# A change to a kernel

A Trainium2 kernel in raw Bass. Each change is traced through the code before it is run; then its result is given, and at the end why.

## The inputs

From the reference program:

~~~python
kernel_name = 'mk_seq_preln_d2_jaxref_r4_711fb6'
~~~

The reference program's inputs, by name, type and shape:

~~~text
L0_attn_x: float32 [4, 1024, 256]
L0_attn_W_attn: float32 [256, 768]
L0_attn_b_attn: float32 [768]
L0_attn_W_proj: float32 [256, 256]
L0_attn_b_proj: float32 [256]
L0_ffn_wqkv: float32 [2, 256, 1536]
L0_ffn_q_scale: float32 [2, 64]
L0_ffn_k_scale: float32 [2, 64]
L0_ffn_wo: float32 [2, 512, 256]
L0_ffn_ln_g: float32 [2, 256]
L0_ffn_ln_b: float32 [2, 256]
L0_ffn_w1: float32 [2, 256, 1364]
L0_ffn_b1: float32 [2, 1364]
L0_ffn_w2: float32 [2, 682, 256]
L0_ffn_b2: float32 [2, 256]
L1_attn_W_in: float32 [256, 1024]
L1_attn_conv_w: float32 [4, 512]
L1_attn_conv_b: float32 [512]
L1_attn_W_x: float32 [512, 48]
L1_attn_W_dt: float32 [16, 512]
L1_attn_b_dt: float32 [512]
L1_attn_A_log: float32 [512, 16]
L1_attn_D: float32 [512]
L1_attn_W_out: float32 [512, 256]
L1_ffn_w_router: float32 [256, 32]
L1_ffn_w_gate: float32 [32, 256, 256]
L1_ffn_w_up: float32 [32, 256, 256]
L1_ffn_w_down: float32 [32, 256, 256]
~~~

## The kernel

This version passes the check below. Parts that the changes do not touch are left out, as marked.

~~~python
from contextlib import ExitStack
from itertools import accumulate
import numpy as np
import concourse.bass as bass
from concourse import mybir
from concourse.alu_op_type import AluOpType as ALU
ACT = mybir.ActivationFunctionType
AX = mybir.AxisListType
F32 = mybir.dt.float32
BF16 = mybir.dt.bfloat16
I32 = mybir.dt.int32
U32 = mybir.dt.uint32
P = 128
SEQS, SEQ, DIM = 4, 1024, 256
TOKENS = SEQS * SEQ
TILES = TOKENS // P
CHUNK = 512
# ... lines 18 to 25 left out
NEG = -1e30
class Count:
    def __init__(self, sem, n, unroll=2, ahead=2):
        self.sem, self.n, self.unroll, self.ahead = sem, n, unroll, ahead
# ... lines 30 to 35 left out
class Transfers:
# ... lines 37 to 39 left out
        for sem in self.sems:
            eng.sem_inc(sem, self.n)
    def done(self, i, u, k=None):
        return self.sems[u], i * self.n + (self.n + (self.n if k is None else 16 * k))
    def before(self, i, u):
        return self.sems[u], i * self.n + self.n
class Pool_:
# ... lines 47 to 52 left out
    def sb(self, name, shape, dt=F32):
        return self.ctx.enter_context(self.nc.sbuf_tensor(f"{self.tag}_{name}", shape, dt))
    def ps(self, name, shape, dt=F32):
        return self.ctx.enter_context(self.nc.psum_tensor(f"{self.tag}_{name}", shape, dt))
    def sem(self, name):
        self.sems.append(self.nc.alloc_semaphore(f"{self.tag}_{name}"))
        return self.sems[-1]
    def transfers(self, name, n=1):
        return Transfers(self.sem(name + "_even"), self.sem(name + "_odd"), n)
    def count(self, name, n, unroll=2, ahead=2):
        return Count(self.sem(name), n, unroll, ahead)
# ... lines 64 to 94 left out
        self.sp, self.passed = sp, passed
    def wait_ge(self, sem, value):
        self.sp.wait_ge(sem, value)
        self.sp.sem_inc(self.passed, 1)
# ... lines 99 to 128 left out
def phase_qkv(nc, T):
    with ExitStack() as ctx:
# ... lines 131 to 133 left out
        ident = a.sb("ident", [P, P])
# ... lines 135 to 160 left out
        turned = a.sem("turned")
# ... lines 162 to 172 left out
        def reached(eng, sem, value):
            if value > 0:
                eng.wait_ge(sem, value)
# ... lines 176 to 296 left out
        def _(pe):
            def turn(c):
                pe.wait_ge(xn_ready, c + 1)
                reached(pe, xT_ready, c)
                for k in range(KD):
                    for t in range(CT):
                        last = nc.tensor.transpose(pT[:, k, t * P:(t + 1) * P], xn[:, c % 2, t, k * P:(k + 1) * P],
                                                   ident[:, :])
                last.then_inc(turned, 1)
# ... lines 306 to 352 left out
def phase_attention(nc, T):
    with ExitStack() as ctx:
# ... lines 355 to 359 left out
        NM, NE = len(max_units), len(exp_units)
# ... lines 361 to 374 left out
        turned = {g: n for n, (kind, g, half) in enumerate(stream) if kind == "turn" and half == 1}
        ident = a.sb("ident", [P, P])
# ... lines 377 to 398 left out
        fixed = a.sem("fixed")
# ... lines 400 to 408 left out
        weighted = a.sem("weighted")
# ... lines 410 to 416 left out
        def reached(eng, sem, value):
            if value > 0:
                eng.wait_ge(sem, value)
# ... lines 420 to 422 left out
        def beside(g, e):
            before = max_target(g, e - 1) if e else (max_target(g - 1, NE - 1) if g else NM)
# ... lines 425 to 502 left out
        def _(dve):
# ... lines 504 to 534 left out
            def take(f):
                dve.wait_ge(weighted, steps_done(f))
# ... lines 537 to 561 left out
        def _(act):
            for n, (kind, g, at) in enumerate(stream):
                act.wait_ge(scored_T, n + 1)
                if kind == "turn":
                    if g >= 2:
                        act.wait_ge(q_shifted, 64 * (g - 1))
                    nc.scalar.copy(shift_rows[:, g % 2, at, :], p_exp[:, n % SCORES, :]).then_inc(exped, 1)
# ... lines 569 to 579 left out
        def _(pe):
            pe.wait_ge(cast, 1)
            pe.wait_ge(fixed, 32)
# ... lines 583 to 597 left out
            def turn(n, g, half):
                pe.wait_ge(shift_ready, g + 1)
                reached(pe, exped, n - SCORES + 1)
                for t in range(4):
                    last = nc.tensor.matmul(p_exp[:, n % SCORES, t * P:(t + 1) * P], shift[:, g % 2, 4 * half + t, :],
                                            ident_b[:, :], start=True, stop=True)
                last.then_inc(scored_T, 1)
# ... lines 605 to 618 left out
            def weigh(g, step):
                Q, kb, _ = exp_units[GH * step]
                u = g % SETS
                skip = width(Q, kb)
                if step == 0:
                    pe.wait_ge(v_ready, g + 1)
                if kb == 0:
                    reached(pe, taken, 2 * g + Q - 1)
                pe.wait_ge(exped, place[g, GH * step + GH - 1] + 1)
                for h in range(GH):
                    x = NE * g + GH * step + h
                    last = nc.tensor.matmul(p_acc[32 * h:32 * h + 32, Q, skip:512], v[:, u, kb, h, :],
                                            probs[:, x % PROBS, skip:512], start=kb == 0, stop=kb == 4 * Q + 3,
                                            tile_position=(0, 32 * h))
                last.then_inc(weighted, 1)
# ... lines 634 to 646 left out
def phase_project(nc, T):
    with ExitStack() as ctx:
# ... lines 649 to 657 left out
        fixed = a.sem("fixed")
# ... lines 659 to 669 left out
        def _(sp):
# ... lines 671 to 673 left out
            sp.dma_start(w[:, :, :], T["w_proj"].rearrange("(k p) n -> p k n", p=P)).then_inc(fixed, 16)
            for t in range(CT):
                sp.dma_start(bias[:, t, :], T["b_proj"].rearrange("(a n) -> a n", a=1).broadcast_to([P, DIM])
                             ).then_inc(fixed, 16)
# ... lines 678 to 696 left out
            for u in range(2):
                sp.wait_ge(*x1_stored.done(pairs - 1, u))
                sp.wait_ge(*z_stored.done(pairs - 1, u))
            sp.wait_ge(first_row, 16)
        @block.gpsimd
        def _(pool):
            gate = Gate(pool, a.sem("pool_passed"))
            biased.prime(pool)
            pool.wait_ge(fixed, 16 * 5)
            with pool.Fori(0, pairs) as i:
                for u in range(2):
                    gate.wait_ge(*loaded.done(i, u))
# ... lines 709 to 711 left out
        def _(dve):
# ... lines 713 to 715 left out
            with dve.Fori(0, pairs) as i:
                for u in range(2):
                    dve.wait_ge(biased.sem, biased.of(i, u, 1))
                    dve.wait_ge(product.sem, product.of(i, u, 1))
                    dve.wait_ge(*x1_stored.before(i, u))
# ... lines 721 to 725 left out
                    dve.wait_ge(*z_stored.before(i, u))
# ... lines 727 to 737 left out
        def _(pe):
            product.prime(pe)
            pe.wait_ge(fixed, 16 * 5)
            with pe.Fori(0, pairs) as i:
                for u in range(2):
                    pe.wait_ge(*loaded.done(i, u))
# ... lines 744 to 749 left out
LH, LD, WIN = 8, 64, 128
INNER = LH * LD
HALF_D = LD // 2
def rope_tables():
# ... lines 754 to 758 left out
    scale = base[None] ** ((t[:, None] - SEQ // 2) / (WIN // 2))
# ... lines 760 to 763 left out
    before = np.where(np.arange(P)[None] < np.arange(P)[:, None], NEG, 0.0)
# ... lines 765 to 770 left out
def phase_window(nc, T, layer):
    with ExitStack() as ctx:
# ... lines 773 to 775 left out
        ident = a.sb("ident", [P, P])
# ... lines 777 to 785 left out
        before = a.sb("before", [P, 4, P])
# ... lines 787 to 812 left out
        p_y = scores[:, 0:2, :, :].rearrange("p a b c -> p (a b c)")
# ... lines 814 to 849 left out
        weighted = a.sem("weighted")
# ... lines 851 to 857 left out
        def reached(eng, sem, value):
            if value > 0:
                eng.wait_ge(sem, value)
# ... lines 861 to 865 left out
        def _(sp):
            def load(i):
# ... lines 868 to 871 left out
                if starts(i) and i:
                    sp.dma_start(before[1:P, u, :], T["z"][tok + 1:tok + P, P:DIM]).then_inc(loaded[u], 16)
                    sp.dma_start(before[0:1, u, :], T["zeros"][0:1, 0:P]).then_inc(loaded[u], 16)
                else:
                    sp.dma_start(before[:, u, :], T["z"][tok:tok + P, P:DIM]).then_inc(loaded[u], 16)
            sp.dma_start(ident[:, :], T["ident"][:, :]).then_inc(ident_loaded, 16)
# ... lines 878 to 894 left out
        def _(pool):
# ... lines 896 to 913 left out
            def rotated(i):
# ... lines 915 to 921 left out
                nc.gpsimd.tensor_tensor(qr[:, :, :], qka[:, 0, :, :], qkb[:, 0, :, :], ALU.add).then_inc(q_rotated, 1)
# ... lines 923 to 925 left out
                nc.gpsimd.tensor_scalar(rq[:, u, :], rnorm[:, u, 0, :], 1e12, 8.0, ALU.min, ALU.mult).then_inc(rq_ready, 1)
# ... lines 927 to 929 left out
        def _(dve):
            def norms(i):
                dve.wait_ge(squared, i + 1)
                nc.vector.tensor_reduce(norm2[:, i % 2, :], square[:, :, :], AX.X, ALU.add).then_inc(norm_ready, 1)
            def rotate(i, between=None):
# ... lines 935 to 947 left out
                nc.vector.tensor_tensor(qkb[:, :, :, hi], qk[:, :, :, lo], table(1, hi), ALU.mult).then_inc(qab_ready, 1)
# ... lines 949 to 951 left out
            def scale(i):
# ... lines 953 to 955 left out
                nc.vector.tensor_tensor(kr[:, :, :], ksum[:, :, :],
                                        rnorm[:, i % 2, 1, :].rearrange("p (h a) -> p h a", a=1)
                                        .broadcast_to([P, LH, LD]), ALU.mult).then_inc(k_rotated, 1)
# ... lines 959 to 971 left out
            def turned(i):
# ... lines 973 to 979 left out
            def divide(i):
                dve.wait_ge(weighted, i + 1)
# ... lines 982 to 985 left out
            def residual(i):
                dve.wait_ge(projected, i + 1)
                reached(dve, stored[i % 2], 16 * (i // 2))
                nc.vector.tensor_tensor(z1[:, i % 2, :], p_z, base[:, i % 4, :], ALU.add).then_inc(z1_ready, 1)
# ... lines 990 to 1006 left out
        def _(act):
            act.dma_start(wqkv[:, :, :], T["wqkv"][layer].rearrange("(k p) n -> p k n", p=P)).then_inc(wqkv_loaded, 16)
            for n, name in enumerate(("q_scale", "k_scale")):
                row = T[name][layer:layer + 1, :]
                act.dma_start(factor[:, 2 * n, :], row.broadcast_to([P, LD])).then_inc(rope_loaded, 16)
                for side in range(2):
                    here, other = side * HALF_D, (1 - side) * HALF_D
                    act.dma_start(factor[:, 2 * n + 1, here:here + HALF_D],
                                  row[:, other:other + HALF_D].broadcast_to([P, HALF_D])).then_inc(rope_loaded, 16)
            def put_hT(i):
                act.wait_ge(h_turned, i + 1)
                reached(act, v_done, i - 1)
                nc.scalar.copy(hT[:, i % 2, :, :].rearrange("p k n -> p (k n)"), p_h).then_inc(hT_ready, 1)
# ... lines 1020 to 1024 left out
            def put_v(i):
                act.wait_ge(v_done, i + 1)
                reached(act, weighted, i)
                nc.scalar.copy(v[:, i % 2, :], p_v[:, :]).then_inc(v_ready, 1)
# ... lines 1029 to 1048 left out
            def widen(i):
                act.wait_ge(inv_ready, i + 1)
                reached(act, inv_spread, i)
                nc.scalar.copy(inv_wide[:, :, :], inv[:, :].rearrange("p (h a) -> p h a", a=1)
                               .broadcast_to([P, LH, LD])).then_inc(wide_ready, 1)
            def put_invT(i):
                act.wait_ge(inv_spread, i + 1)
                reached(act, yT_ready, i)
                nc.scalar.copy(invT[:, :, :].rearrange("p t q -> p (t q)"), p_inv).then_inc(invT_ready, 1)
# ... lines 1058 to 1076 left out
        def _(pe):
            def turn_h(i):
# ... lines 1079 to 1082 left out
                nc.tensor.transpose(p_h[:, P:2 * P], before[:, i % 4, :], ident[:, :]).then_inc(h_turned, 1)
# ... lines 1084 to 1105 left out
            def score(i):
                pe.wait_ge(qkT_ready, i + 1)
                reached(pe, yT_ready, i)
                kind = 2 if starts(i) else i % 2
# ... lines 1110 to 1127 left out
            def weigh(i, half):
                if half == 0:
                    pe.wait_ge(pT_first, i + 1)
                    pe.wait_ge(v_ready, i + 1)
                else:
                    pe.wait_ge(pT_second, i + 1)
                for t in range(2 * half, 2 * half + 2):
                    for s in range(2):
                        for e in range(2):
                            n = 2 * t + e
                            last = nc.tensor.matmul(p_y[LD * e:LD * e + LD, t * P:(t + 1) * P],
                                                    v[:, s, n * LD:(n + 1) * LD], pT[:, place[n], s, :],
                                                    start=s == 0, stop=s == 1, tile_position=(0, LD * e))
                if half == 1:
                    last.then_inc(weighted, 1)
# ... lines 1143 to 1183 left out
def phase_feed_forward(nc, T, layer, last_layer):
    with ExitStack() as ctx:
        a = Pool_(nc, ctx, f"E{layer}")
        src, dst = T["z1"], T["x2"] if last_layer else T["z"]
# ... lines 1188 to 1190 left out
        ident = a.sb("ident", [P, P])
# ... lines 1192 to 1211 left out
        p_T = a.ps("p_T", [P, KD, CHUNK])
# ... lines 1213 to 1230 left out
        turned = a.sem("turned")
# ... lines 1232 to 1235 left out
        summed = a.sem("summed")
# ... lines 1237 to 1240 left out
        def reached(eng, sem, value):
            if value > 0:
                eng.wait_ge(sem, value)
# ... lines 1244 to 1249 left out
        def _(sp):
            col = lambda ap: ap.rearrange("(m p) -> p m", p=P)
            one = lambda ap: ap.rearrange("(p m) -> p m", m=1)
            tiles = lambda ap: ap.rearrange("(t p) d -> p t d", p=P)
            def load(i):
                u, tok = i % 2, i * CHUNK
                reached(sp, hn_ready, i - 1)
                sp.dma_start(h[:, u, :, 0:P], tiles(src[tok + 1:tok + 1 + CHUNK, 0:P])).then_inc(loaded[u], 16)
                if starts(i):
                    sp.dma_start(h[0:1, u, 0, P:DIM], T["zeros"][0:1, 0:P]).then_inc(loaded[u], 16)
                    sp.dma_start(h[1:P, u, 0, P:DIM], src[tok + 1:tok + P, P:DIM]).then_inc(loaded[u], 16)
                    sp.dma_start(h[:, u, 1:CT, P:DIM], tiles(src[tok + P:tok + CHUNK, P:DIM])).then_inc(loaded[u], 16)
                else:
                    sp.dma_start(h[:, u, :, P:DIM], tiles(src[tok:tok + CHUNK, P:DIM])).then_inc(loaded[u], 16)
            def load_rest(i):
                u, tok = i % 2, i * CHUNK
                reached(sp, z2_ready, i - 1)
                sp.dma_start(rest[:, u, :, :], tiles(src[tok + 1:tok + 1 + CHUNK, :])).then_inc(rest_loaded[u], 16)
                if last_layer:
                    sp.dma_start(x1[:, u, :, :], tiles(T["x1"][tok:tok + CHUNK, :])).then_inc(rest_loaded[u], 16)
            load(0)
            sp.dma_start(ident[:, :], T["ident"][:, :]).then_inc(ident_loaded, 16)
# ... lines 1272 to 1287 left out
            for t in range(CT):
                sp.dma_start(b2[:, t, :], T["b2"][layer:layer + 1, :].broadcast_to([P, DIM])).then_inc(b2_loaded, 16)
# ... lines 1290 to 1323 left out
        def _(dve):
# ... lines 1325 to 1342 left out
            def gate(i, m):
                cols = slice(0, CHUNK if m < FM - 1 else HALF)
                dve.wait_ge(gelu, FM * i + m + 1)
                nc.vector.scalar_tensor_tensor(act_out[:, i % 2, m, cols], p_ag[:, m % 2, 0, cols], b1[:, 0, m:m + 1],
                                               gated[:, m % 2, cols], ALU.add, ALU.mult).then_inc(act_ready, 1)
            def residual(i):
# ... lines 1349 to 1351 left out
                dve.wait_ge(summed, i + 1)
                nc.vector.tensor_tensor(z2[:, u, :, :], p_out[:, :, :], rest[:, u, :, :], ALU.add).then_inc(z2_ready, 1)
# ... lines 1354 to 1366 left out
        def _(act):
            def put_hT(i):
                act.wait_ge(turned, i + 1)
                reached(act, product, FM * (i - 1))
                for k in range(KD):
                    nc.scalar.activation(hT[:, i % 2, k, :], p_T[:, k, :], ACT.Identity, bias=shift[:, k:k + 1],
                                         scale=gain[:, k:k + 1]).then_inc(hT_ready, 1)
# ... lines 1374 to 1393 left out
        def _(pe):
            def turn(i):
                pe.wait_ge(hn_ready, i + 1)
                reached(pe, hT_ready, KD * i)
                for k in range(KD):
                    for t in range(CT):
                        last = nc.tensor.transpose(p_T[:, k, t * P:(t + 1) * P], hn[:, i % 2, t, k * P:(k + 1) * P],
                                                   ident[:, :])
                last.then_inc(turned, 1)
# ... lines 1403 to 1422 left out
            def reduce(i):
# ... lines 1424 to 1437 left out
                last.then_inc(summed, 1)
# ... lines 1439 to 1449 left out
XT = DI // P
NS, RANK = 16, DIM // 16
TAPS = 4
def phase_front(nc, T):
    with ExitStack() as ctx:
# ... lines 1455 to 1461 left out
        ident = a.sb("ident", [P, P])
# ... lines 1463 to 1480 left out
        xs = a.sb("xs", [P, 3, XT, CHUNK])
# ... lines 1482 to 1491 left out
        p_T = a.ps("p_T", [P, CHUNK])
# ... lines 1493 to 1505 left out
        turned = a.sem("turned")
# ... lines 1507 to 1527 left out
        def reached(eng, sem, value):
            if value > 0:
                eng.wait_ge(sem, value)
        def place(k):
            per = SEQ // CHUNK
# ... lines 1533 to 1544 left out
        def _(sp):
            rows = lambda ap: ap.rearrange("(m p) -> p m", p=P)
            tiles = lambda ap: ap.rearrange("(m p) n -> p m n", p=P)
# ... lines 1548 to 1555 left out
            sp.dma_start(ident[:, :], T["ident"][:, :]).then_inc(ident_loaded, 16)
# ... lines 1557 to 1563 left out
            sp.dma_start(w_x[:, :, :], tiles(T["w_x"])).then_inc(small_loaded, 16)
            for m in range(XT):
                sp.dma_start(w_dt[32 * m:32 * m + RANK, :], T["w_dt"][:, m * P:(m + 1) * P]).then_inc(small_loaded, 16)
            for k in range(K + 2):
# ... lines 1568 to 1576 left out
                if k < K:
# ... lines 1578 to 1580 left out
                    sp.dma_start(region("xs", k), xs[:, k % 3, :, :]).then_inc(xs_stored[k % 3], 16)
# ... lines 1582 to 1586 left out
            for u in range(2):
                for done in (z_stored, ndt_stored, ndu_stored):
                    sp.wait_ge(done[u], 16 * K // 2)
# ... lines 1590 to 1633 left out
        def _(dve):
# ... lines 1635 to 1644 left out
            def normalise(k):
                u = k % 2
                dve.wait_ge(rstd_ready, k + 1)
                reached(dve, turned, KD * k)
                for t in range(CT):
                    last = nc.vector.tensor_scalar(xn[:, t, :], x[:, u, t, :], mean_var[:, u, t, 0:1],
                                                   rstd[:, u, t:t + 1], ALU.subtract, ALU.mult)
# ... lines 1652 to 1657 left out
            def convolve(k):
# ... lines 1659 to 1661 left out
                for n, m in enumerate(ON_DVE):
                    nc.vector.tensor_scalar(conv[:, n, :], xin[:, b, m, at:at + CHUNK], conv_w[:, m, 0:1], None, ALU.mult)
                for j in range(1, TAPS):
                    dve.drain()
                    for n, m in enumerate(ON_DVE):
                        last = nc.vector.scalar_tensor_tensor(conv[:, n, :], xin[:, b, m, at + j:at + j + CHUNK],
                                                              conv_w[:, m, j:j + 1], conv[:, n, :], ALU.mult, ALU.add)
                last.then_inc(conv_ready, 1)
            def logs_first(k):
                dve.wait_ge(series_ready, k + 1)
                nc.vector.tensor_tensor(poly[:, :, :], poly[:, :, :], ex[:, :, :], ALU.mult)
                dve.drain()
                nc.vector.scalar_tensor_tensor(poly[:, :, :], poly[:, :, :], -0.5, ex[:, :, :], ALU.add, ALU.mult)
            def logs_second(k):
                dve.drain()
                nc.vector.scalar_tensor_tensor(poly[:, :, :], poly[:, :, :], 1.0, ex[:, :, :], ALU.add, ALU.mult)
# ... lines 1678 to 1704 left out
        def _(act):
            def put_xT(k):
                for c in range(KD):
                    act.wait_ge(turned, KD * k + c + 1)
                    reached(act, made, USES * (k - 2) + 2 * XT)
                    nc.scalar.copy(xT[:, k % 2, c, :], p_T[:, :]).then_inc(xT_ready, 1)
            def put_low(k):
# ... lines 1712 to 1714 left out
                nc.scalar.copy(low[:, k % 2, :], p_low[:, :]).then_inc(low_ready, 1)
# ... lines 1716 to 1721 left out
            def put_lin(k, pair):
# ... lines 1723 to 1725 left out
                for n in range(2):
                    m = 2 * pair + n
                    nc.scalar.activation(lin[:, k % 2, m, :], p_dt[:, n, :], ACT.Identity, bias=dt_b[:, m:m + 1], scale=-1.0
                                         ).then_inc(lin_ready, 1)
            def put_xs(k):
                reached(act, xs_stored[k % 3], 16 * (k // 3))
                reached(act, ndu_ready, k - 2)
                for n, m in enumerate(ON_PE):
                    use = USES * k + 2 * XT + n
                    act.wait_ge(made, use + 1)
                    nc.scalar.activation(xs[:, k % 3, m, :], p_o[:, use % BANKS, :], ACT.Silu, bias=conv_b[:, m:m + 1]
                                         ).then_inc(xs_ready, 1)
                act.wait_ge(conv_ready, k + 1)
                for n, m in enumerate(ON_DVE):
                    nc.scalar.activation(xs[:, k % 3, m, :], conv[:, n, :], ACT.Silu, bias=conv_b[:, m:m + 1]
                                         ).then_inc(xs_ready, 1)
            def logs(k):
# ... lines 1743 to 1746 left out
                nc.scalar.activation(ex[:, :, :], lg[:, :, :], ACT.Exp, scale=-1.0).then_inc(ex_ready, 1)
# ... lines 1748 to 1774 left out
        def _(pe):
            def turn(k):
                pe.wait_ge(xn_ready, k + 1)
                for c in range(KD):
                    reached(pe, xT_ready, KD * k + c)
                    for t in range(CT):
                        last = nc.tensor.transpose(p_T[:, t * P:(t + 1) * P], xn[:, t, c * P:(c + 1) * P], ident[:, :])
                    last.then_inc(turned, 1)
# ... lines 1783 to 1790 left out
            def convolve(k):
                _, b, at = place(k)
                for i, m in enumerate(ON_PE):
# ... lines 1794 to 1800 left out
            def lower(k):
                reached(pe, low_ready, k)
                for m in range(XT):
                    pe.wait_ge(xs_ready, XT * k + m + 1)
                    last = nc.tensor.matmul(p_low[:, :], w_low[:, m, :], xs[:, k % 3, m, :],
# ... lines 1806 to 1817 left out
            turn(0)
            pe.wait_ge(w_loaded, 16 * KD)
            for k in range(K + 1):
                if k < K:
                    for j in range(XT):
                        project(k, j)
                if k == 1:
                    pe.wait_ge(small_loaded, 16 * (TAPS + 3 + XT))
                if k >= 1:
                    lower(k - 1)
                if k < K:
                    project(k, XT)
                    project(k, XT + 1)
                if k >= 1:
                    raise_dt(k - 1, 0)
                if k < K:
                    project(k, XT + 2)
                    project(k, XT + 3)
                if k >= 1:
                    raise_dt(k - 1, 1)
                if k < K:
                    if k == 0:
                        pe.wait_ge(built, 1)
                    convolve(k)
                if k + 1 < K:
                    turn(k + 1)
SMALL = 1.0 / 64
def phase_scan(nc, T):
    with ExitStack() as ctx:
        a = Pool_(nc, ctx, "H")
# ... lines 1848 to 1856 stand in the diff
        rate = a.sb("rate", [P, XT, NS])
        skip = a.sb("skip", [P, XT])
        skip_diag = a.sb("skip_diag", [P, XT, P])
        ndt = a.sb("ndt", [P, 2, SEQ])
        ndu = a.sb("ndu", [P, 2, SEQ])
# ... lines 1862 to 1874 stand in the diff
        dt_loaded = [a.sem(f"dt_loaded_{b}") for b in range(2)]
        tail_loaded = [a.sem(f"tail_loaded_{b}") for b in range(2)]
        row_loaded = [a.sem(f"row_loaded_{s}") for s in range(NS)]
        decayed = a.sem("decayed")
        fed = a.sem("fed")
# ... lines 1880 to 1892 stand in the diff
            sp.dma_start(rate[:, :, :], T["a_log"].rearrange("(m p) s -> p m s", p=P)).then_inc(fixed, 16)
            sp.dma_start(skip[:, :], T["d"].rearrange("(m p) -> p m", p=P)).then_inc(fixed, 16)
            def rows(g):
                i, m = tiles[g]
                return slice(i * DI + m * P, i * DI + (m + 1) * P)
            def load_dt(g):
                reached(sp, scanned, NS * (g - 1))
                for dst, name in ((ndt, "ndt"), (ndu, "ndu")):
                    sp.dma_start(dst[:, g % 2, :], T[name][rows(g), :]).then_inc(dt_loaded[g % 2], 16)
            def load_tail(g):
                reached(sp, stored[g % 2], 16 * (g // 2))
                for dst, name in ((xs, "xs"), (sz, "sz")):
                    sp.dma_start(dst[:, g % 2, :], T[name][rows(g), :]).then_inc(tail_loaded[g % 2], 16)
            def load_row(i, s):
# ... lines 1907 to 1923 stand in the diff
            for g in range(len(tiles)):
                i, m = tiles[g]
                if g + 1 < len(tiles):
                    load_dt(g + 1)
                if g:
# ... lines 1929 to 1934 stand in the diff
            store(len(tiles) - 1)
            for b in range(2):
# ... lines 1937 to 1942 stand in the diff
            for n, (g, s) in enumerate(units):
# ... lines 1944 to 1952 stand in the diff
            for m in range(XT):
                nc.gpsimd.tensor_scalar(skip_diag[:, m, :], ident[:, :], skip[:, m:m + 1], None, ALU.mult)
            nc.gpsimd.tensor_scalar(minus[:, :], ident[:, :], -1.0, None, ALU.mult).then_inc(diag_ready, 1)
            def feeds(n):
                g, s = units[n]
                i, m = tiles[g]
# ... lines 1959 to 1982 stand in the diff
            def times_c(n):
                g, s = units[n]
# ... lines 1985 to 2046 stand in the diff
def phase_moe(nc, T):
    with ExitStack() as ctx:
        a = Pool_(nc, ctx, "I")
        K, XB, RING, XE, YR, YB = CHUNKS, 4, 10, 8, 4, 8
        REST = CAPACITY - P
        N = CT * EXPERTS
        ident = a.sb("ident", [P, P])
        upto = a.sb("upto", [P, P])
        ones = a.sb("ones", [P, P])
        spare = a.sb("spare", [P, TILES])
        w = a.sb("w", [P, XT, DIM])
        w_r = a.sb("w_r", [P, KD, EXPERTS])
        number = a.sb("number", [P, CT, EXPERTS])
        power = a.sb("power", [P, CT])
        stats = a.sb("stats", [P, CT, 6])
        mean_var = a.sb("mean_var", [P, 2, CT, 2])
        spread = a.sb("spread", [P, CT])
        rstd = a.sb("rstd", [P, 2, CT])
        ygT = a.sb("ygT", [P, 2, XT, CHUNK])
        x = a.sb("x", [P, 2, CT, DIM])
        x3 = a.sb("x3", [P, 2, CT, DIM])
        xt = a.sb("xt", [P, XB, CT, DIM])
        base = a.sb("base", [P, TILES, DIM])
        xT = a.sb("xT", [P, 2, KD, CHUNK])
        top = a.sb("top", [P, CT])
# ... lines 2072 to 2098 left out
        bank = a.ps("bank", [P, 8, 512])
        p_out = bank[:, 0:4, :].rearrange("p (u t) (s d) -> p u (t s) d", u=2, s=2)
        p_T = bank[:, 4:6, :]
# ... lines 2102 to 2106 left out
        p_y = bank[:, 6:8, :].rearrange("p u (s d) -> p u s d", s=2)
        fixed = a.sem("fixed")
# ... lines 2109 to 2121 left out
        turned = a.sem("turned")
# ... lines 2123 to 2144 left out
        def reached(eng, sem, value):
            if value > 0:
                eng.wait_ge(sem, value)
        @block.sync
        def _(sp):
            tiles = lambda ap: ap.rearrange("(t p) d -> p t d", p=P)
            halves = lambda ap: ap.rearrange("(k p) n -> p k n", p=P)
            def load(c):
                u, per = c % 2, SEQ // CHUNK
                row, at = c // per * DI, c % per * CHUNK
# ... lines 2155 to 2157 left out
                sp.dma_start(x[:, u, :, :], tiles(T["x2"][c * CHUNK:(c + 1) * CHUNK, :])).then_inc(x_loaded[u], 16)
            def load_weights(e):
                r = e % RING
                reached(sp, down, e - RING + 1)
                for dst, name in ((wg, "w_gate"), (wu, "w_up"), (wd, "w_down")):
                    sp.dma_start(dst[:, r, :, :], halves(T[name][e * DIM:(e + 1) * DIM, :])).then_inc(w_loaded[r], 16)
# ... lines 2164 to 2169 left out
            sp.dma_start(ident[:, :], T["ident"][:, :]).then_inc(fixed, 16)
            load(1)
            for t in range(CT):
                sp.dma_start(number[:, t, :], T["numbers"][:, :]).then_inc(fixed, 16)
            sp.dma_start(upto[:, :], T["upto"][:, :]).then_inc(fixed, 16)
            sp.dma_start(spare[:, :], T["spare"][:, :]).then_inc(fixed, 16)
# ... lines 2176 to 2189 left out
        def _(pool):
# ... lines 2191 to 2193 left out
            def inverse(c):
                pool.wait_ge(var_ready, c + 1)
                nc.gpsimd.tensor_scalar(spread[:, :], mean_var[:, c % 2, :, 1], EPS, None, ALU.add)
# ... lines 2197 to 2204 left out
            def sums(c):
                pool.wait_ge(xt_ready, c + 1)
                nc.gpsimd.tensor_tensor(base[:, c * CT:(c + 1) * CT, :], x3[:, c % 2, :, :], xt[:, c % XB, :, :], ALU.add
# ... lines 2208 to 2222 left out
        def _(dve):
            wide = lambda ap: ap.rearrange("p (t e) -> p t e", e=1).broadcast_to([P, CT, EXPERTS])
            def residual(c):
# ... lines 2226 to 2229 left out
                nc.vector.tensor_tensor(x3[:, u, :, :], p_out[:, u, :, :], x[:, u, :, :], ALU.add).then_inc(x3_ready, 1)
# ... lines 2231 to 2239 left out
            def normalise(c):
# ... lines 2241 to 2243 left out
                for t in range(CT):
                    last = nc.vector.tensor_scalar(xt[:, c % XB, t, :], x3[:, c % 2, t, :], mean_var[:, c % 2, t, 0:1],
                                                   rstd[:, c % 2, t:t + 1], ALU.subtract, ALU.mult)
# ... lines 2247 to 2304 left out
            def put_y(e):
# ... lines 2306 to 2309 left out
                nc.vector.tensor_copy(y[0:REST, b, 1, :], p_y[0:REST, u, 1, :]).then_inc(y_ready, 1)
            def combine(t):
                dve.wait_ge(fetched[t % YB], 16 * (t // YB + 1))
                nc.vector.scalar_tensor_tensor(base[:, t, :], fetched_y[:, t % YB, :], weight[:, t:t + 1], base[:, t, :],
                                               ALU.mult, ALU.add).then_inc(out_ready, 1)
            nc.vector.memset(carry[:, 0, :], 0.0)
            for c in range(K + 2):
# ... lines 2317 to 2319 left out
                if c == 1:
                    dve.wait_ge(fixed, 16 * (3 + CT))
# ... lines 2322 to 2340 left out
        def _(act):
# ... lines 2342 to 2349 left out
            def put_xT(c):
                act.wait_ge(turned, c + 1)
                reached(act, routed, c - 1)
                nc.scalar.copy(xT[:, c % 2, :, :], p_T).then_inc(xT_ready, 1)
# ... lines 2354 to 2376 left out
        def _(pe):
# ... lines 2378 to 2386 left out
            def turn(c):
                pe.wait_ge(xt_ready, c + 1)
                reached(pe, xT_ready, c)
                for k in range(KD):
                    for t in range(CT):
                        last = nc.tensor.transpose(p_T[:, k, t * P:(t + 1) * P], xt[:, c % XB, t, k * P:(k + 1) * P],
                                                   ident[:, :])
                last.then_inc(turned, 1)
# ... lines 2395 to 2402 left out
            def ranks(c):
# ... lines 2404 to 2410 left out
                nc.tensor.matmul(p_rank, ones[:, :], carry[:, u, :].rearrange("p (t e) -> p t e", t=1)
                                 .broadcast_to([P, CT, EXPERTS]), start=False, stop=True).then_inc(ranked, 1)
# ... lines 2413 to 2445 left out
            for c in range(K + 2):
                if c < K:
                    project(c)
                if c == 1:
                    pe.wait_ge(fixed, 16 * (3 + CT))
# ... lines 2451 to 2508 left out
    arrays, T = {}, {}
# ... lines 2510 to 2513 left out
        T[name] = nc.dram_tensor(f"in_{name}", a.shape, mybir.dt.from_np(a.dtype), kind="ExternalInput").ap()
    for name, shape in _BETWEEN.items():
        T[name] = nc.dram_tensor(f"between_{name}", shape, F32, kind="Internal").ap()
    for name in ("q_parts", "k_parts"):
        T[name] = nc.dram_tensor(f"between_{name}", (3 * SEQS * DIM, SEQ), BF16, kind="Internal").ap()
# ... lines 2519 to 2522 left out
~~~

## The check

Each version is built for the chip and then run in the instruction-level simulator with its race detector on. The run must end, and the outputs must be finite and agree with the reference within bounds. A version can fail by a data race, a semaphore race, a deadlock, NaN or inf, wrong values, a read of memory that it has not written, or a refusal by the build. The simulator fills memory that was never written with NaN and refuses most reads of bytes that still belong to an earlier tile. The race detector takes semaphore waits and drains, with what follows from them, as order. Queue order serves between TensorE's matmuls and transposes, except in the row-tile case below; on another engine it does not order a compute instruction's write after an earlier compute instruction's read, whatever the distance. It also counts as data races, when nothing orders them, two engines on one PSUM bank and 32-partition quadrant, reads included; two matmuls from different row tiles of one tiling mode into one bank and quadrant; and two Pool instructions in which different Q7 cores both read or both write the same 16 partitions, the cores being counted from each operand's start partition. A wait on an engine's compute instruction covers its earlier compute instructions. Most reads of SBUF or PSUM bytes last written under another tensor's name are refused, padding included.

## Change 1, to the kernel above

~~~diff
--- before.py
+++ after.py
@@ -1848,9 +1848,15 @@
         tiles = [(i, m) for i in range(SEQS) for m in range(XT)]
         units = [(g, s) for g in range(len(tiles)) for s in range(NS)]
         NU = len(units)
-        shared = [s % 3 == 1 for g, s in units]
-        shared_before = list(accumulate(shared, initial=0))
-        own_before = [n - k for n, k in enumerate(shared_before)]
+        CLASS = "TTDPTDTDPTDTPDTD"
+        NB = SEQ // P
+        HB = NB // 2
+        NEXT_C = CLASS.index("P", NS // 2)
+        kind = [CLASS[s] for g, s in units]
+        before = {c: list(accumulate((k == c for k in kind), initial=0)) for c in "TDP"}
+        per = {c: CLASS.count(c) for c in "TDP"}
+        weighted = [s for s in range(NS) if CLASS[s] != "T"]
+        row_bytes = [16 if CLASS[s] == "T" else 32 for s in range(NS)]
         AHEAD = 4
         ident = a.sb("ident", [P, P])
         minus = a.sb("minus", [P, P])
@@ -1862,13 +1868,17 @@
         xs = a.sb("xs", [P, 2, SEQ])
         sz = a.sb("sz", [P, 2, SEQ])
         bs = a.sb("bs", [P, NS, SEQ])
-        cs = a.sb("cs", [P, NS, SEQ])
+        cs = a.sb("cs", [P, len(weighted), SEQ])
+        c_rows = a.sb("c_rows", [NS, SEQ])
+        cT = a.sb("cT", [P, 2, NB, NS])
+        turning = a.sb("turning", [P, 3, SEQ])
+        sT = a.sb("sT", [P, 2, NB, P])
         feed = a.sb("feed", [P, AHEAD, SEQ])
         handed = a.sb("handed", [P, 2, SEQ])
         part = a.sb("part", [P, 3, SEQ])
         pool_part = a.sb("pool_part", [P, 2, SEQ])
         decay = a.ps("decay", [P, 2, SEQ])
-        state = a.ps("state", [P, SEQ])
+        p_T = a.ps("p_T", [P, 2, HB, P])
         p_y = a.ps("p_y", [P, 2, CHUNK])
         fixed = a.sem("fixed")
         diag_ready = a.sem("diag_ready")
@@ -1880,13 +1890,23 @@
         scanned = a.sem("scanned")
         parted = a.sem("parted")
         pool_parted = a.sem("pool_parted")
-        summed = a.sem("summed")
+        d_summed = a.sem("d_summed")
+        p_summed = a.sem("p_summed")
+        t_summed = a.sem("t_summed")
+        c_loaded = a.sem("c_loaded")
+        turned = a.sem("turned")
+        copied = a.sem("copied")
         yg_ready = a.sem("yg_ready")
         stored = [a.sem(f"stored_{b}") for b in range(2)]
         block = ctx.enter_context(nc.Block())
         def reached(eng, sem, value):
             if value > 0:
                 eng.wait_ge(sem, value)
+        def use_of(n):
+            i = units[n][0] // XT
+            return before["T"][n] + 1 + i + (n % (XT * NS) > (XT - 1) * NS + NEXT_C and i + 1 < SEQS)
+        def use_of_c(i):
+            return before["T"][(XT * i - 1) * NS + NEXT_C] + i if i else 0
         @block.sync
         def _(sp):
             sp.dma_start(ident[:, :], T["ident"][:, :]).then_inc(fixed, 16)
@@ -1907,17 +1927,24 @@
                 if i:
                     done = NS * (XT * i - 1) + s + 1
                     sp.wait_ge(scanned, done)
-                    sp.wait_ge(parted, own_before[done])
-                    sp.wait_ge(pool_parted, shared_before[done])
-                for dst, at in ((bs, s), (cs, NS + s)):
-                    sp.dma_start(dst[:, s, :], T["bc"][i * 2 * NS + at:i * 2 * NS + at + 1, :]
+                    sp.wait_ge(parted, before["D"][done])
+                    sp.wait_ge(pool_parted, before["P"][done])
+                sp.dma_start(bs[:, s, :], T["bc"][i * 2 * NS + s:i * 2 * NS + s + 1, :]
+                             .broadcast_to([P, SEQ])).then_inc(row_loaded[s], 16)
+                if s in weighted:
+                    sp.dma_start(cs[:, weighted.index(s), :], T["bc"][i * 2 * NS + NS + s:i * 2 * NS + NS + s + 1, :]
                                  .broadcast_to([P, SEQ])).then_inc(row_loaded[s], 16)
+            def load_c(i):
+                if i:
+                    sp.wait_ge(turned, 2 * use_of_c(i - 1) + 2)
+                sp.dma_start(c_rows[:, :], T["bc"][i * 2 * NS + NS:(i + 1) * 2 * NS, :]).then_inc(c_loaded, 16)
             def store(g):
                 sp.wait_ge(yg_ready, g + 1)
                 sp.dma_start(T["ygT"][rows(g), :], sz[:, g % 2, :]).then_inc(stored[g % 2], 16)
             load_dt(0)
             load_row(0, 0)
             load_row(0, 1)
+            load_c(0)
             load_tail(0)
             for s in range(2, NS):
                 load_row(0, s)
@@ -1929,6 +1956,8 @@
                     store(g - 1)
                 if g + 1 < len(tiles):
                     load_tail(g + 1)
+                if m == 0 and i + 1 < SEQS:
+                    load_c(i + 1)
                 if m == XT - 1 and i + 1 < SEQS:
                     for s in range(NS):
                         load_row(i + 1, s)
@@ -1937,6 +1966,22 @@
                 sp.wait_ge(stored[b], 16 * len(tiles) // 2)
         @block.scalar
         def _(act):
+            def put_c(i):
+                for h in range(2):
+                    act.wait_ge(turned, 2 * use_of_c(i) + h + 1)
+                    nc.scalar.copy(cT[:, i % 2, h * HB:(h + 1) * HB, :], p_T[:, h, :, 0:NS]).then_inc(copied, 1)
+            def weigh(n):
+                g, s = units[n]
+                i, k = g // XT, before["T"][n]
+                act.wait_ge(copied, 2 * use_of_c(i) + 2)
+                if k >= 2:
+                    act.wait_ge(t_summed, k - 1)
+                for h in range(2):
+                    act.wait_ge(turned, 2 * use_of(n) + h + 1)
+                    for b in range(HB):
+                        last = nc.scalar.activation(sT[:, k % 2, h * HB + b, :], p_T[:, h, b, :], ACT.Copy,
+                                                    scale=cT[:, i % 2, h * HB + b, s:s + 1])
+                    last.then_inc(copied, 1)
             act.wait_ge(fixed, 48)
             nc.scalar.activation(rate[:, :, :], rate[:, :, :], ACT.Exp)
             act.drain()
@@ -1944,9 +1989,23 @@
                 m = tiles[g][1]
                 if s == 0:
                     act.wait_ge(dt_loaded[g % 2], 32 * (g // 2 + 1))
-                reached(act, scanned, n - 1)
+                if n >= 2 and kind[n - 2] == "D":
+                    act.wait_ge(parted, before["D"][n - 1])
+                else:
+                    reached(act, scanned, n - 1)
                 nc.scalar.activation(decay[:, n % 2, :], ndt[:, g % 2, :], ACT.Exp, scale=rate[:, m, s:s + 1]
                                      ).then_inc(decayed, 1)
+                if n == 1:
+                    put_c(0)
+                if n >= 2:
+                    i = units[n - 2][0] // XT + 1
+                    if units[n - 2] == (XT * i - 1, NEXT_C) and i < SEQS:
+                        put_c(i)
+                    if kind[n - 2] == "T":
+                        weigh(n - 2)
+            for n in (NU - 2, NU - 1):
+                if kind[n] == "T":
+                    weigh(n)
         @block.gpsimd
         def _(pool):
             pool.wait_ge(fixed, 48)
@@ -1959,24 +2018,23 @@
                 if s == 0:
                     pool.wait_ge(dt_loaded[g % 2], 32 * (g // 2 + 1))
                 if m == 0:
-                    pool.wait_ge(row_loaded[s], 32 * (i + 1))
+                    pool.wait_ge(row_loaded[s], row_bytes[s] * (i + 1))
                 reached(pool, scanned, n - AHEAD + 1)
                 nc.gpsimd.tensor_tensor(feed[:, n % AHEAD, :], ndu[:, g % 2, :], bs[:, s, :], ALU.mult
                                         ).then_inc(fed, 1)
             def shared_product(n):
                 g, s = units[n]
-                k = shared_before[n]
+                k = before["P"][n]
                 if tiles[g][1] == 0:
                     pool.wait_ge(row_loaded[s], 32 * (tiles[g][0] + 1))
                 pool.wait_ge(scanned, n + 1)
-                if k >= 2:
-                    pool.wait_ge(summed, [j for j in range(n) if shared[j]][k - 2] + 1)
-                nc.gpsimd.tensor_tensor(pool_part[:, k % 2, :], handed[:, k % 2, :], cs[:, s, :], ALU.mult
+                reached(pool, p_summed, k - 1)
+                nc.gpsimd.tensor_tensor(pool_part[:, k % 2, :], handed[:, k % 2, :], cs[:, weighted.index(s), :], ALU.mult
                                         ).then_inc(pool_parted, 1)
             for n in range(NU + 2):
                 if n < NU:
                     feeds(n)
-                if n >= 2 and shared[n - 2]:
+                if n >= 2 and kind[n - 2] == "P":
                     shared_product(n - 2)
         @block.vector
         def _(dve):
@@ -1985,62 +2043,106 @@
                 i, m = tiles[g]
                 if m == 0:
                     dve.wait_ge(row_loaded[s], 32 * (i + 1))
-                k = own_before[n]
+                k = before["D"][n]
+                reached(dve, d_summed, k - 2)
                 dve.wait_ge(scanned, n + 1)
-                if k >= 3:
-                    dve.wait_ge(summed, [j for j in range(n) if not shared[j]][k - 3] + 1)
-                nc.vector.tensor_tensor(part[:, k % 3, :], state[:, :], cs[:, s, :], ALU.mult).then_inc(parted, 1)
+                nc.vector.tensor_tensor(part[:, k % 3, :], decay[:, n % 2, :], cs[:, weighted.index(s), :], ALU.mult
+                                        ).then_inc(parted, 1)
             def tail(g):
                 dve.wait_ge(tail_loaded[g % 2], 32 * (g // 2 + 1))
-                dve.wait_ge(summed, NS * (g + 1))
+                dve.wait_ge(d_summed, per["D"] * (g + 1))
+                dve.wait_ge(p_summed, per["P"] * (g + 1))
+                dve.wait_ge(t_summed, per["T"] * (g + 1))
                 nc.vector.tensor_tensor(sz[:, g % 2, :], p_y[:, :, :].rearrange("p a b -> p (a b)"),
                                         sz[:, g % 2, :], ALU.mult).then_inc(yg_ready, 1)
-            waiting = None
             for n, (g, s) in enumerate(units):
-                k = shared_before[n]
-                if not shared[n]:
-                    if waiting is not None:
-                        times_c(waiting)
-                    waiting = n
+                k = before[kind[n]][n]
                 dve.wait_ge(decayed, n + 1)
                 dve.wait_ge(fed, n + 1)
-                if shared[n]:
+                if kind[n] == "P":
                     reached(dve, pool_parted, k - 1)
                     out = handed[:, k % 2, :]
+                elif kind[n] == "T":
+                    if k >= 3:
+                        dve.wait_ge(turned, 2 * use_of([j for j in range(n) if kind[j] == "T"][k - 3]) + 2)
+                    out = turning[:, k % 3, :]
                 else:
-                    reached(dve, parted, own_before[n])
-                    out = state[:, :]
+                    out = decay[:, n % 2, :]
                 nc.vector.tensor_tensor_scan(out, decay[:, n % 2, :], feed[:, n % AHEAD, :], 0.0,
                                              ALU.mult, ALU.add).then_inc(scanned, 1)
-                if shared[n] and waiting is not None:
-                    times_c(waiting)
-                    waiting = None
-                if g and s == 2:
+                if kind[n] == "D":
+                    times_c(n)
+                if g and s == 1:
                     tail(g - 1)
-            if waiting is not None:
-                times_c(waiting)
             tail(len(tiles) - 1)
         @block.tensor
         def _(pe):
-            pe.wait_ge(fixed, 48)
-            pe.wait_ge(diag_ready, 1)
-            for n, (g, s) in enumerate(units):
-                if s == 0:
-                    reached(pe, yg_ready, g)
-                    pe.wait_ge(tail_loaded[g % 2], 32 * (g // 2 + 1))
-                    for c in range(2):
-                        nc.tensor.matmul(p_y[:, c, :], skip_diag[:, tiles[g][1], :],
-                                         xs[:, g % 2, c * CHUNK:(c + 1) * CHUNK], start=True, stop=False)
-                if shared[n]:
-                    pe.wait_ge(pool_parted, shared_before[n] + 1)
-                    src = pool_part[:, shared_before[n] % 2, :]
-                else:
-                    pe.wait_ge(parted, own_before[n] + 1)
-                    src = part[:, own_before[n] % 3, :]
+            started = set()
+            def skip_term(g):
+                if g in started:
+                    return
+                started.add(g)
+                reached(pe, yg_ready, g)
+                pe.wait_ge(tail_loaded[g % 2], 32 * (g // 2 + 1))
+                for c in range(2):
+                    nc.tensor.matmul(p_y[:, c, :], skip_diag[:, tiles[g][1], :],
+                                     xs[:, g % 2, c * CHUNK:(c + 1) * CHUNK], start=True, stop=False)
+            def turn_c(i):
+                u = use_of_c(i)
+                pe.wait_ge(c_loaded, 16 * (i + 1))
+                for h in range(2):
+                    if u:
+                        pe.wait_ge(copied, 2 * u + h - 1)
+                    for b in range(HB):
+                        at = (h * HB + b) * P
+                        last = nc.tensor.transpose(p_T[:, h, b, 0:NS], c_rows[:, at:at + P], ident[0:NS, 0:NS])
+                    last.then_inc(turned, 1)
+            def turn(n):
+                u, k = use_of(n), before["T"][n]
+                pe.wait_ge(scanned, n + 1)
+                for h in range(2):
+                    pe.wait_ge(copied, 2 * u + h - 1)
+                    for b in range(HB):
+                        at = (h * HB + b) * P
+                        last = nc.tensor.transpose(p_T[:, h, b, :], turning[:, k % 3, at:at + P], ident[:, :])
+                    last.then_inc(turned, 1)
+            def bring(n):
+                g, s = units[n]
+                skip_term(g)
+                k = before["T"][n]
+                for h in range(2):
+                    pe.wait_ge(copied, 2 * use_of(n) + h + 1)
+                    for b in range(HB):
+                        last = nc.tensor.matmul(p_y[:, h, b * P:(b + 1) * P], sT[:, k % 2, h * HB + b, :], minus[:, :],
+                                                start=False, stop=False)
+                last.then_inc(t_summed, 1)
+            def add(n, src, done):
+                g, s = units[n]
+                skip_term(g)
                 for c in range(2):
                     last = nc.tensor.matmul(p_y[:, c, :], minus[:, :], src[:, c * CHUNK:(c + 1) * CHUNK],
                                             start=False, stop=s == NS - 1)
-                last.then_inc(summed, 1)
+                last.then_inc(done, 1)
+            pe.wait_ge(fixed, 48)
+            pe.wait_ge(diag_ready, 1)
+            turn_c(0)
+            for n in range(NU + 5):
+                if 0 <= n - 4 < NU and kind[n - 4] == "P":
+                    k = before["P"][n - 4]
+                    pe.wait_ge(pool_parted, k + 1)
+                    add(n - 4, pool_part[:, k % 2, :], p_summed)
+                if 0 <= n - 2 < NU and kind[n - 2] == "T":
+                    bring(n - 2)
+                if 0 <= n - 1 < NU and kind[n - 1] == "D":
+                    k = before["D"][n - 1]
+                    pe.wait_ge(parted, k + 1)
+                    add(n - 1, part[:, k % 3, :], d_summed)
+                if n < NU:
+                    i = units[n][0] // XT + 1
+                    if units[n] == (XT * i - 1, NEXT_C) and i < SEQS:
+                        turn_c(i)
+                    if kind[n] == "T":
+                        turn(n)
 EXPERTS = 32
 CAPACITY = int(-(-1.25 * TOKENS // EXPERTS))
 SLOTS = EXPERTS * CAPACITY
~~~

### Trace

1. Hunks in order.
- Hunk 1: `CLASS` sorts the 16 states into T, D and P. `NEXT_C`, `kind`, `before`, `per`, `weighted` and `row_bytes` replace `shared`.
- Hunk 2: `cs` shrinks to the weighted rows. `c_rows`, `cT`, `turning` and `sT` are new in SBUF. PSUM `state` becomes `p_T`.
- Hunk 3: `summed` splits in three; `c_loaded`, `turned` and `copied` are new; `use_of` and `use_of_c` number the uses of `p_T`.
- Hunks 4 and 5 (sync): `load_row` loads T rows without C; `load_c` is added.
- Hunks 6 and 7 (scalar): `put_c`, `weigh`, a changed wait before the decay.
- Hunk 8 (gpsimd): thresholds and the index into `cs` changed.
- Hunk 9 (vector, tensor): the scan goes to `handed`, `turning` or in place into `decay`; PE gains `turn_c`, `turn`, `bring`, `add`, `skip_term`.

2. Class numbers. T is s = 0,1,4,6,9,11,14 (7), D is 2,5,7,10,13,15 (6), P is 3,8,12 (3), which adds to 16. `NEXT_C` is 8. `weighted` has 9 rows.

3. Space. PSUM: `decay` 8 KiB is 4 banks, `p_T` is 2×4×128×4 = 4 KiB or 2 banks, `p_y` 2 banks: 8 banks exactly. Each half `h` of `p_T` is one bank. SBUF: `cs` gives back 28 KiB; the new tensors take 4+1+12+8 = 25 KiB. It shrinks.

4. Row loads. T rows post 16 per sequence and the pool waits `row_bytes[s] * (i + 1)`. D and P post 32, and `times_c` and `shared_product` wait `32 * (i + 1)`. A reload waits for `scanned`, `parted` and `pool_parted` through that unit. `scanned` implies `fed`, so the reads of `bs` are done; the `cs` readers are the D and P products. Every consumer wait has passed before the next increments are issued.

5. Numbering of `p_T`. Use 0 is `turn_c(0)`. `use_of(0)` = 0+1+0 = 1. For a later unit it is T units before, plus sequences' C turns 0..i, plus one if past s = 8 in the sequence's last tile and another sequence follows. PE performs `turn_c(i)` at exactly that unit, a P, so no T coincides. ACT runs `put_c(0)` at n = 1 and `weigh(0)` at n = 2, then both kinds by n-2, the same order. `turned` and `copied` both count two per use.

6. Is `p_T` overwritten while ACT reads it? PE `turn` waits `2 * u + h - 1`: for u = 1, h = 0 that is 1, the copy of use 0's half 0; h = 1 waits 2. ACT waits `2 * use_of(n) + h + 1` before reading half h. PE and ACT therefore never meet in one bank. The 16-row C transposes share banks with the full ones, but these waits also separate them, so no reliance on queue order across tile sizes remains.

7. `cT`: the `scale` operand is written by the same engine. `act.wait_ge(copied, 2 * use_of_c(i) + 2)` orders the write before the read. The write after read two sequences later: `put_c(i)` waits `turned` of a use whose transpose waited `copied` of the preceding weigh, whose completion covers older ones. That closes it.

8. `sT[k % 2]`: `t_summed >= k-1` means `bring` of k-2 finished. `turning[k % 3]`: the scan waits for both turned halves of T number k-3; the list index picks that unit correctly. `part[k % 3]`: `d_summed >= k-2` covers k-3. `pool_part`: `p_summed >= k-1` covers k-2. `handed`: `pool_parted >= k-1`.

9. In-place D scan. For n = 2, the scan reads and writes `decay[:, 0]`; `times_c(2)` waits `scanned >= 3`. ACT's decay for n = 4 sees `kind[2] == "D"` and waits `parted >= before["D"][3]` = 1. For T or P it waits `scanned >= n-1`, unit n-2. So slot n%2, two banks of its own, is never shared by ACT and DVE. The scan takes one PSUM input and `feed` from SBUF, which respects the one-PSUM-tensor limit for VectorE that the Trainium skill's PSUM page gives.

10. Can the tile boundary deadlock? Let b = 16g. PE step b does P(b-4), `bring(b-2)`, D(b-1), then `turn(b)`. `bring(b-2)` needs `weigh(b-2)`, which ACT issues after decay b; that decay needs unit b-2 scanned and tile g's `dt_loaded`. Step b+1 needs scan b+1, which DVE performs before `tail(g-1)`. The tail waits 6g, 3g and 7g, all produced in step b. Step b+2 is the first `skip_term(g)`, waiting `yg_ready >= g` from that tail. ACT's `weigh(b)` after decay b+2 needs only `turn(b)` and older brings. No cycle.

11. Middle trip around C. At s = 8 `turn_c` needs the weigh of s = 6, issued after decay 8. `turn` of s = 9 needs `put_c`, issued after decay 10, which waits scan 8. Scan 9 needs decay 9. This advances. `load_c(i+1)` is issued at the sequence's first tile and waits for `turned` of C i; `c_rows` reads are thus finished. The last trip: the PE loop to NU+4 covers P at NU-4, T at NU-2 and D at NU-1; ACT's closing loop covers T at NU-2.

12. Accumulation in `p_y`. `skip_term` starts each bank once per tile over all 512 columns; later matmuls use `start=False`, so 128-column pieces add. `stop` falls at s = 15, a D, after P 12 and T 14 in step b; the next tile's start comes at b+2, after the tail's read.

13. Arithmetic. `p_T` holds time on partitions, channels in columns; `cT[:, i % 2, h * HB + b, s]` is C for that time. `bring` gives `sT.T @ minus`, channels by time, negated like `add`. Block h*4+b lands at columns b*128 of bank h. Correct. `c_rows` takes rows NS..2NS of the sequence, as before.

14. Operand legality. `ACT.Copy` with a `[P,1]` pointer scale fits the engine's scale input, which the Trainium skill's ScalarE page says may be per-partition; the builder's own checks on Copy are not shown. The transpose uses a 16×16 identity with 16 input partitions, and fp32 on both sides.

15. Forecast: buffers, counts and the tile boundary all close. The riskiest new access is the refill of `p_T`, closed by `pe.wait_ge(copied, 2 * u + h - 1)`; the remaining doubt is the builder's view of Copy with a pointer scale. The version should pass.

Verdict before the run: it passes the check (chance of passing: 86 in 100).

### Result

The version passed the check. It also gave the right result on a Trainium2 chip.

## Why change 1 passed

A near version deadlocked:

~~~text
DeadlockException: Deadlock detected!
simulate(): machine quiescent with 40 timeline(s) still parked — deadlock:
  The program has branches, so an instruction said to be still to come may never run.
  Core 0: PE is stuck at I-33945 (Matmult, kernel.py:2113): H_copied (Sem132) is 230 and must be >= 231. Everything found on this core that adds to it h
~~~

From that version to this one:

~~~diff
--- before.py
+++ after.py
@@ -2004,4 +2004,7 @@
                     if kind[n - 2] == "T":
                         weigh(n - 2)
+            for n in (NU - 2, NU - 1):
+                if kind[n] == "T":
+                    weigh(n)
         @block.gpsimd
         def _(pool):
~~~

The easiest place to break is the tail of a skewed pipeline. ACT runs `weigh(n - 2)` inside the loop over units, so the last two units have no later trip to serve them. `CLASS[14]` is "T", so unit `NU - 2` needs a `weigh`; `kind[NU - 1]` is "D" and needs none. The closing `for n in (NU - 2, NU - 1):` on ACT supplies it, matching PE's `for n in range(NU + 5):`, which reaches `bring(NU - 2)` at n = `NU`.

The near version lacks those three lines. Its message fits the count: 230 increments are uses 0 to 114 of `p_T`, two each. With 16 tiles (XT = 4, inferred from the count) there are 112 T units and 4 C turns, 116 uses. The last T unit has `use_of` = 111 + 1 + 3 = 115, and `bring` first waits `2 * 115 + 0 + 1` = 231. No instruction is left to post it. Counted from the hunk headers, line 2113 of the near version is the Matmult of `bring`.

The rule comes from the code: each wait for a unit's data in a consumer's drained tail needs the producer's tail drained equally far. In this version 232 is reached and `tail` of the last tile completes.

The trace in hindsight. The forecast was right. Step 11 decided it: it runs the last trip and names "ACT's closing loop covers T at NU-2", the very lines the near version lacks. Steps 5 and 6 give the numbering and the wait that order `p_T`; step 10 closes the tile boundary. The result settles step 14's open doubt, that the builder accepts `ACT.Copy` with a `[P,1]` `scale`, and the chip run gave the right result too. Step 14 left that doubt open because the builder's checks are not shown; no other step rests on a guess.

To carry over. When a change makes one engine lag its loop by some units while another engine consumes its output, run the last units by hand and check that the producer's closing loop posts the highest semaphore value the consumer waits for.
